# A change to a kernel

A Trainium2 kernel in raw Bass. Each change is traced through the code before it is run; then its result is given, and at the end why.

## The inputs

From the reference program:

~~~python
kernel_name = 'mk_vit_tower_d1_tok_img512_r4_bef040'
~~~

The reference program's inputs, by name, type and shape:

~~~text
x: float32 [128, 3, 224, 224]
L0_tok_W: float32 [128, 2352]
L0_tok_b: float32 [128]
L0_tok_class_token: float32 [1, 128]
L0_tok_pos_embed: float32 [65, 128]
L0_attn_W_ih: float32 [512, 128]
L0_attn_W_hh: float32 [512, 128]
L0_attn_b_ih: float32 [512]
L0_attn_b_hh: float32 [512]
L0_ffn_router_w: float32 [16, 128]
L0_ffn_router_b: float32 [16]
L0_ffn_w1: float32 [16, 512, 128]
L0_ffn_b1: float32 [16, 512]
L0_ffn_w2: float32 [16, 128, 512]
L0_ffn_b2: float32 [16, 128]
~~~

## The kernel

This version passes the check below. Parts that the changes do not touch are left out, as marked.

~~~python
from contextlib import ExitStack
import numpy as np
import concourse.bass as bass
from concourse import mybir
P = 128
B, C, IMG, GRID, HID = 128, 3, 224, 8, 128
PATCH = IMG // GRID
IN_D = C * PATCH * PATCH
T = GRID * GRID + 1
KC = IN_D // P
KREST = IN_D - KC * P
KBIAS = 64
KS = 8
E, FF = 16, 512
FC = FF // P
TOKENS = T * B
HALVES = 2
ROWS = HALVES * P
CAP = TOKENS + ROWS
TILES_B = (2 * TOKENS - E) // ROWS + E
ROW = HID + 2
EPS = 1e-5
W_SCALE = 1024.0
G_SCALE = 256.0
E_SCALE = 256.0
PIECE = 256
PIECES = E * 2 * FF // PIECE
# ... lines 28 to 40 stand in the diff
NP = 24
NO_ROW = float(1 << 20)
CHUNK = 6
BETWEEN, AHEAD_OF_END = 5, 3
FIRST_SPAN, SECOND_SPAN = 32, 48
CHUNKS = [(t, min(CHUNK, T - t)) for t in range(0, BETWEEN * CHUNK, CHUNK)]
CHUNKS += [(t, min(CHUNK, T - t)) for t in range(BETWEEN * CHUNK, T, CHUNK)]
NB = 4
FIRST_IN = EARLY + E
SECOND_IN = (2 * P * SECOND_SPAN - E) // ROWS + E
BACK_AT = 53
EVERY = 5
assert BETWEEN * CHUNK <= FIRST_SPAN and (BETWEEN + AHEAD_OF_END) * CHUNK <= SECOND_SPAN
assert (2 * P * FIRST_SPAN - E) // ROWS + E <= FIRST_IN
# ... lines 55 to 57 left out
def constants():
# ... lines 59 to 63 left out
    c[:, C_EBASE:C_TOK] = np.arange(E) * CAP
# ... lines 65 to 67 left out
    c[:, C_J] = ROWS * np.arange(P)
    return c
def tower(nc, x, w, w_rest, cls, pos, w_ih, w_hh, b_ih, b_hh, rw, rb, we, b1, b2, const, out):
# ... lines 71 to 73 left out
    with ctx:
# ... lines 75 to 78 left out
        sent = nc.dram_tensor("sent", [E * CAP + ROWS, ROW], F32, kind="Internal").ap()
# ... lines 80 to 105 left out
        late = ex_lo[:, E // 2:E, :, :].rearrange("p e m f -> p (e m f)").bitcast(F32)
# ... lines 107 to 159 left out
        tabj = sb("tabj", [P, 2, TILES_B])
        warm = sb("warm", [P, 1])
        diagonals = sb("diagonals", [P, 2, TILES_B])
        tabi = sb("tabi", [1, 2, TILES_B], I32)
        padi = sb("padi", [1, E], I32)
        pad = sb("pad", [P, HALVES, ROW])
# ... lines 166 to 173 left out
        xTs = [part(ROWS).bitcast(F16) for _ in range(2)]
        hhi = [part(FC * ROWS // 2).bitcast(F16) for _ in range(4)]
        hlo = [part(FC * ROWS // 2).bitcast(F16) for _ in range(4)]
# ... lines 177 to 189 left out
        def ps_in(j):
            return bank[6 if alternates(j, SINGLE_IN) else 0][:, 0:ROWS]
        def ps_down(j):
            return bank[4 if alternates(j, SINGLE_DOWN) else 1][:, 0:HALVES * HID]
        def ps_up(n, half):
            return bank[(3, 7, 2, 5)[2 * (n % 2) + half]]
        def ps_ranks(g, a, b):
            return (ps_rank[:, a * E:b * E] if ready(g) <= AHEAD else ps_logit[:, (UG + a) * E:(UG + b) * E])
# ... lines 198 to 228 left out
        pad_rows, pads = sem("pad_rows"), sem("pads")
        xt_in = [sem(f"xt_in{i}") for i in range(4)]
        b2_in = [sem(f"b2_in{i}") for i in range(4)]
        in_ps, in_hi, in_done = sem("in_ps"), sem("in_hi"), sem("in_done")
        up_ps, gelu_done, hhi_done, hlo_done = sem("up_ps"), sem("gelu_done"), sem("hhi_done"), sem("hlo_done")
        down_ps, y_done = sem("down_ps"), sem("y_done")
        tagged, dst_done = sem("tagged"), sem("dst_done")
        y_out = [sem(f"y_out{i}") for i in range(NO)]
        bk_in = [sem(f"bk_in{i}") for i in range(NB)]
        under, exp_done, gate_done = sem("under"), sem("exp_done"), sem("gate_done")
        add_a, add_b, scaled_second = sem("add_a"), sem("add_b"), sem("scaled_second")
        out_done = sem("out_done")
        N_FIRST, N_WEIGHTS, N_CONST = 2, 4, 3
# ... lines 242 to 254 stand in the diff
                eng.wait_ge(early_done, 2)
            if j == EARLY:
                eng.wait_ge(late_done, 2)
        def place(t):
            g = max(i for i in range(GROUPS) if STARTS[i] <= t)
            return g, t - STARTS[g]
        def quick(g):
            return SIZES[g] < UG
# ... lines 263 to 279 stand in the diff
            return ready(g) + (1 if g < THIN else 0)
        def token_at(slots, n):
            return next((t for t in range(max(n - 5, 0), min(n, T - 1) + 1) if slots(t) == n), -1)
        def send_slots():
            slots, n, room = {}, 0, 0
            for t in range(T):
                for choice in range(2):
# ... lines 287 to 298 stand in the diff
        def through(eng, s, t):
            eng.wait_ge(s, (t + 1))
        SOFTMAX = ((0, FIRST_SPAN, ready(3) + 4), (FIRST_SPAN, SECOND_SPAN, ready(5) + 2))
        LOADS = {**{BACK_AT + EVERY * m: m for m in range(BETWEEN)}, BACK_AT + 17: 5, BACK_AT + 21: 6, BACK_AT + 25: 7}
        STORES = {BACK_AT + EVERY * m + 9: m for m in range(BETWEEN)}
        SCALED = {BACK_AT + 2 + EVERY * m + k: (m, i) for m in range(BETWEEN)
                  for k, i in enumerate(((0,), (1,), (2,), (3,), (4, 5)))}
        ADDED = {BACK_AT + 4 + EVERY * m + k: (m, i) for m in range(BETWEEN)
                 for k, i in enumerate(((0, 1), (2, 3), (4, 5)))}
        SUMMED = {BACK_AT + 7 + EVERY * m + k: (m, k) for m in range(BETWEEN) for k in range(2)}
        def tiles_landed(eng, tiles):
# ... lines 310 to 316 left out
        def rows_of(region, row):
            return region[bass.ds(row, ROWS), :].rearrange("(p a) w -> p a w", a=HALVES)
# ... lines 319 to 324 left out
        def _(sp):
            at_row, at_expert, at_pad = (sp.alloc_register(name) for name in ("at_row", "at_expert", "at_pad"))
            def load_patches(t):
                q = (t - 1) % NX
                row = (t - 1) * IN_D
                here = x[bass.ds(row, KC * P), :].rearrange("(p c) b -> p c b", c=KC)
# ... lines 331 to 334 left out
                sp.dma_start(xraw[q][0:KREST, KC, :], x[bass.ds(row + KC * P, KREST), :]
# ... lines 336 to 342 left out
            def step(n):
                t = n + 6
                if 2 <= t <= T - 1:
                    if t <= NX:
                        sp.wait_ge(ones_in, t)
                    else:
                        sp.wait_ge(tok_done, (t - NX))
                        sp.wait_ge(lo_done, (t - NX))
                    load_patches(t)
                t = n + 4
                if 0 <= t <= T - 1:
                    if t >= NPOS:
                        through(sp, h0_done, t - NPOS)
                    sp.dma_start(posr[:, t % NPOS, :],
                                 pos[bass.ds(t, 1), :].rearrange("a h -> (a h)").partition_broadcast(P)
                                 ).then_inc(pos_in[t % NPOS], 16)
                if n == -4:
                    for dst, src in ((wih[:, :, :], w_ih), (whh[:, :, :], w_hh),
                                     (lbias[:, 0, :], b_ih), (lbias[:, 1, :], b_hh)):
                        sp.dma_start(dst, src).then_inc(weights_in, 16)
                if n == -3:
                    for dst, src in ((rws[:, :], rw), (rbs[:, :, :], rb.partition_broadcast(P)), (b1s[:, :], b1)):
                        sp.dma_start(dst, src).then_inc(const_in, 16)
                for piece in pieces_of(n + 2):
                    if piece >= NE:
                        through(sp, ex_lo_done, piece - NE)
                    sp.dma_start(ex_raw[:, piece % NE, :], we[:, bass.ds(piece * PIECE, PIECE)]
                                 ).then_inc(ex_in[piece % NE], 16)
# ... lines 371 to 383 stand in the diff
                    through(sp, add_b, m - NB)
                sp.dma_start(bk[m % NB][:, 0:2 * size, :], back.rearrange("(b r) h -> b r h", r=2 * T)
                             [:, 2 * t:2 * (t + size), :]).then_inc(bk_in[m % NB], 16)
            def store_out(m):
                t, size = CHUNKS[m]
                through(sp, add_b, m)
                sp.dma_start(out[:, t:t + size, :], h1[:, t:t + size, :]).then_inc(out_done, 16)
            def step_b(n):
                j = n + 3
                if 0 <= j <= TILES_B - 1:
                    if j == 0:
# ... lines 395 to 398 left out
                    if j == EARLY:
                        for t in range(T - NP, T):
                            rows_sent(sp, t)
                        sp.wait_ge(pads, 16 * (E + 1))
# ... lines 403 to 406 left out
                    sp.reg_load(at_row, tabi[0:1, 1, j:j + 1])
                    row = sp.snap(at_row, min_val=0, max_val=E * CAP)
                    sp.dma_start(xt[j % 4], rows_of(sent, row)).then_inc(xt_in[j % 4], 16)
                j = n + 1
                if 0 <= j <= TILES_B - 1:
# ... lines 412 to 416 left out
                    sp.reg_load(at_expert, tabi[0:1, 0, j:j + 1])
                    e = sp.snap(at_expert, min_val=0, max_val=E - 1)
# ... lines 419 to 423 left out
                if n in LOADS:
                    if LOADS[n] == 0:
                        sp.wait_ge(ex_lo_done, PIECES)
# ... lines 427 to 431 left out
            slots(step, step_b)
            store_out(BETWEEN)
            tiles_landed(sp, TILES_B)
# ... lines 435 to 440 left out
        def _(act):
# ... lines 442 to 459 left out
                act.activation(wih_hi[:, :, :], wih, ACT.Copy, scale=G_SCALE)
                act.activation(whh_hi[:, :, :], whh, ACT.Copy, scale=0.5 * G_SCALE)
                act.activation(tri16[:, :], cst[:, C_TRI:C_ONE], ACT.Copy)
                act.activation(ones16[:, :], cst[:, C_ONE:C_IOTA], ACT.Copy).then_inc(setup_act, 1)
            def step(n):
                if 0 <= n <= T - 1:
                    through(act, gates_ps, n)
                    if n == 0:
                        act.wait_ge(setup_dve, 4)
                    for g in range(4):
                        last = act.activation(gate[:, GATE_AT[g], :], ps_gate[n % 2][:, g * B:(g + 1) * B], ACT.Tanh,
                                              bias=lbias[:, 2, g:g + 1],
                                              scale=(1.0 if g == 2 else 0.5) / G_SCALE)
                    last.then_inc(gates_done, 1)
                t = token_at(transposes_y, n)
                if t >= 0:
                    through(act, yT_ps, t)
                    if t >= 2:
                        through(act, logit_ps, t - 2)
                    act.activation(ynT[:, t % 2, :], ps_T[:, P:2 * P], ACT.Copy).then_inc(yT_done, 1)
                t = n + 4
                halved = 1 <= t <= T - 1
                if halved:
                    patches_in(act, t)
                    if t <= 2:
                        act.wait_ge(x_head[t - 1], 16)
                    if t > 2:
                        act.wait_ge(tok_done, (t - 2))
                    split(t, 0, KS // 2)
                if 0 <= n <= T - 1:
                    through(act, c_done, n)
                    act.activation(tc[:, :], c2, ACT.Tanh, scale=0.5).then_inc(tc_done, 1)
                    if n == T - 1:
                        act.activation(warm[:, :], cst[:, C_ONE:C_ONE + 1], ACT.Gelu)
                if halved:
# ... lines 495 to 501 stand in the diff
                        rows_sent(act, t - NP)
                    act.activation(pay[:, t % NP, 0:HID], h1[:, t, :], ACT.Identity, bias=shift2[:, t % 2:t % 2 + 1],
                                   scale=rstd[:, 1:2]).then_inc(yn_done, 1)
                t = n + 2
                if 0 <= t <= T - 1:
                    through(act, xT_ps, t)
                    if t >= 2:
                        through(act, gates_ps, t - 2)
                    act.activation(xT_hi[:, t % 2, :], ps_T[:, 0:P], ACT.Copy).then_inc(xT_hi_done, 1)
                for p in pieces_of(n):
                    act.wait_ge(ex_in[p % NE], (p // NE + 1) * 16)
# ... lines 513 to 523 left out
            def scale_second(m, which):
                t, size = CHUNKS[m]
                act.wait_ge(bk_in[m % NB], 16 * (m // NB + 1))
                for i in which:
                    last = act.activation(bk[m % NB][:, 2 * i + 1, :], bk[m % NB][:, 2 * i + 1, :], ACT.Identity,
                                          scale=gates[:, 1, t + i:t + i + 1])
                if which[-1] == size - 1:
                    last.then_inc(scaled_second, 1)
            def gelu(n, half, e):
                act.wait_ge(up_ps, 2 * n + half + 1)
                up = ps_up(n, half)
                for i in range(2):
                    cols = slice(i * ROWS, (i + 1) * ROWS)
# ... lines 537 to 542 left out
                    through(act, down_ps, n - 4)
                act.activation(hhi[n % 4][:, half * 512:(half + 1) * 512], ps_up(n, half)[:, :],
                               ACT.Copy).then_inc(hhi_done, 1)
            def step_b(n):
                if 0 <= n <= TILES_B - 1:
                    tiles_planned(act, n)
                    act.reg_load(expert_of, tabi[0:1, 0, n:n + 1])
                    e = act.snap(expert_of, min_val=0, max_val=E - 1)
                    gelu(n, 0, e)
                if 0 <= n - 1 <= TILES_B - 1:
                    round_off(n - 1, 1)
# ... lines 554 to 564 stand in the diff
            act.wait_ge(gate_done, 6)
            for m in range(BETWEEN + AHEAD_OF_END, len(CHUNKS)):
                scale_second(m, range(CHUNKS[m][1]))
        @block.vector
        def _(dve):
            for q in range(NX):
                dve.memset(xraw[q][KBIAS // 2:KBIAS, KC, :], 0.0)
                dve.memset(xraw[q][KBIAS:KBIAS + 1, KC, :], 1.0).then_inc(ones_in, 1)
            dve.memset(c2, 0.0)
            dve.memset(h2_hi[:, 1, :], 0.0)
            dve.memset(h2_lo[:, 1, :], 0.0)
            dve.memset(pad[:, :, :], 0.0).then_inc(setup_dve, 1)
            dve.wait_ge(setup_dve, 1)
            dve.memset(pad[:, :, HID:HID + 1], NO_ROW)
# ... lines 579 to 582 left out
            def constants_in():
                dve.memset(sums[:, :, :], 0.0)
                dve.memset(clipped[:, :], 0.0)
                dve.memset(bases[:, 2 * E:], float(E * CAP)).then_inc(tabs_clear, 1)
# ... lines 587 to 603 left out
            def step(n):
# ... lines 605 to 609 left out
                for g in range(GROUPS):
                    if starting(g) == n:
                        route_logits(g, STARTS[g], SIZES[g])
# ... lines 613 to 638 left out
                if post:
                    through(dve, st2, t1)
                    ins = dve.bn_aggr(mv[:, 1, :], stats[:, 1, :])
                both = norms(n)
                if both:
                    ins.then_inc(moments, 1)
                    dve.wait_ge(moments, normed(n))
                    dve.tensor_scalar(veps[:, both], mv[:, both, 1], EPS, None, ALU.add).then_inc(veps_done, 1)
                if 0 <= n <= T - 1:
                    through(dve, gates_done, n)
                    dve.scalar_tensor_tensor(cab[:, :, :], gate[:, 0:2, :], 1.0, gate[:, 3:5, :], ALU.add,
# ... lines 650 to 656 stand in the diff
                                             ALU.mult).then_inc(shift_done, 1)
                if pre and post:
                    shift_of(t1)
                if pre:
                    dve.wait_ge(rstd_done, normed(n))
                    if t0 >= 2:
                        through(dve, xT_ps, t0 - 2)
                    dve.tensor_scalar(xn[:, t0 % 2, :], src0, mv[:, 0, 0:1], rstd[:, 0:1], ALU.subtract,
                                      ALU.mult).then_inc(xn_done, 1)
                if 0 <= n <= T - 1:
                    through(dve, tc_done, n)
                    dve.scalar_tensor_tensor(h2_hi[:, n % 2, :], gate[:, 2, :], 1.0, tc[:, :], ALU.add,
                                             ALU.mult).then_inc(h_hi_done, 1)
                    dve.scalar_tensor_tensor(h2[:, n % 2, :], gate[:, 2, :], 1.0, tc[:, :], ALU.add,
                                             ALU.mult).then_inc(h_done, 1)
                    through(dve, h_hi_done, n)
# ... lines 673 to 678 stand in the diff
                    shift_of(t)
                t = n + 4
                if 1 <= t <= T - 1:
                    q, r = (t - 1) % NX, (t - 1) % 2
                    dve.wait_ge(hi_done, t)
                    dve.tensor_tensor(xlo[r][:, :, :], xraw[q][:, 0:KS, :], xhi[r][:, :, :],
                                      ALU.subtract).then_inc(lo_done, 1)
                if n == -2:
                    constants_in()
                if n > T - 1:
                    routing(n)
                    rest_of_choice(n)
                if n == PLAN_B:
                    dve.wait_ge(r_dve, R * GROUPS)
                    dve.tensor_copy(padi[:, :], count[0:1, :]).then_inc(pad_rows, 1)
                if n == ready(3) + 1:
                    dve.wait_ge(r_dve, 3 * R + R_MASK + 2)
# ... lines 696 to 703 stand in the diff
            class Group:
                def __init__(self, g, t0, m, count):
                    self.g, self.m, self.count = g, m, count
                    self.L = lg[:, t0:t0 + m, :]
                    self.D, self.K, self.L2, self.iota = (
                        a[:, 0:m, :] for a in (below, cand, rest, cst[:, C_IOTA:C_EBASE].rearrange(
                            "p (t e) -> p t e", e=E)))
                    self.OH = [oh[:, k, 0:m, :] for k in range(2)]
                    self.most = [top[:, k, t0:t0 + m] for k in range(2)]
                    self.which = (tag[:, t0:t0 + m, 1], second[:, 0:m])
                def by(self, ins):
# ... lines 715 to 718 left out
                def wide(self, row):
                    return row.unsqueeze(2).to_broadcast([P, self.m, E])
                def find(self, k, q):
# ... lines 722 to 728 left out
                    def first():
# ... lines 730 to 732 left out
                    return most, less, candidates, first, mask
# ... lines 734 to 736 left out
                def both(self):
                    self.by(dve.tensor_tensor(mask16[:, 0:self.m, :], self.OH[0], self.OH[1], ALU.add))
                def choose(self, a, b):
                    steps = (*self.find(0, self.L), self.without_first, *self.find(1, self.L2), self.both)
                    assert len(steps) == R_MASK
                    for step in steps[a:b]:
                        if self.g >= 1 or self.count >= 1:
                            self.seen()
                        step()
# ... lines 746 to 763 left out
            def route_slots(g, t0, m):
# ... lines 765 to 772 left out
                assert r.count == R
            def rest_of_choice(n):
                for g in range(GROUPS):
                    k, steps = n - pieces_at(g), R_MASK // slots_taken(g)
                    if 0 <= k < slots_taken(g) and steps > THREE:
                        route_choice(g, STARTS[g], SIZES[g], k * steps + THREE, (k + 1) * steps)
            def routing(n):
                for g in range(GROUPS):
                    if ready(g) == n:
                        route_ranks(g, STARTS[g], SIZES[g])
                    if routed(g) == n:
                        route_slots(g, STARTS[g], SIZES[g])
                for g in range(GROUPS):
                    k, steps = n - pieces_at(g), R_MASK // slots_taken(g)
                    if 0 <= k < slots_taken(g):
                        route_choice(g, STARTS[g], SIZES[g], k * steps, k * steps + min(steps, THREE))
# ... lines 789 to 791 left out
            SHIFT = ROWS.bit_length() - 1
# ... lines 793 to 798 left out
            def tiles_of(row, late, more, less):
# ... lines 800 to 805 left out
                by(late, dve.tensor_copy(row, whole[:, 1, :]))
                seen(late)
            def whole_tiles(s, span):
                tiles_of(ceiled[:, span, :], False, ROWS - 1, cst[:, C_EBASE:C_TOK])
            def plan_piece(k, late):
                m = TILES_B - EARLY if late else EARLY
                j0 = EARLY if late else 0
# ... lines 813 to 824 left out
                if k == 0:
                    if late:
                        tiles_of(lengths[:, 2 * E:], late, ROWS - 1, base[2])
# ... lines 828 to 868 left out
                if k == 6:
# ... lines 870 to 876 left out
                    dve.tensor_scalar(tabi[:, 1, j0:j0 + m], tabj[0:1, 1, j0:j0 + m], float(E * CAP), None,
# ... lines 878 to 881 left out
                if k == 7:
                    by(late, dve.tensor_scalar(clipped[:, 1:], ends, float(EARLY * ROWS), None, ALU.min))
# ... lines 884 to 889 left out
                    seen(late)
                if k == 8:
                    by(late, dve.tensor_tensor(sums[:, 0, LEFT + E:LEFT + 2 * E], ceiled[:, 1, :], base[1],
                                               ALU.subtract))
                    seen(late)
                    by(late, dve.tensor_tensor(base[1], base[1], cst[:, C_EBASE:C_TOK], ALU.add))
                    by(late, dve.tensor_tensor(base[2], ceiled[:, 1, :], cst[:, C_EBASE:C_TOK], ALU.add))
                    seen(late)
            def remainder(n, half):
                dve.wait_ge(hhi_done, 2 * n + half + 1)
                cols = slice(half * 512, (half + 1) * 512)
# ... lines 901 to 906 stand in the diff
                    if j >= 2:
                        dve.wait_ge(up_ps, 2 * (j - 2) + 2)
                    dve.tensor_copy(xTs[j % 2][:, 0:ROWS], ps_in(j)).then_inc(in_hi, 1)
                j = n - 3
                if 0 <= j <= TILES_B - 1:
                    through(dve, down_ps, j)
                    dve.wait_ge(b2_in[j % 4], (j // 4 + 1) * 16)
                    if j >= NO:
                        dve.wait_ge(y_out[j % NO], j // NO * 16 * HALVES)
                    dve.scalar_tensor_tensor(yo[j % NO], ps_down(j).rearrange("p (a h) -> p a h", a=HALVES),
                                             1.0 / E_SCALE,
                                             b2r[:, j % 4, :].unsqueeze(1).to_broadcast([P, HALVES, HID]), ALU.mult,
                                             ALU.add).then_inc(y_done, 1)
                j = n + 1
                if 0 <= j <= TILES_B - 1:
# ... lines 922 to 927 stand in the diff
                if 0 <= n <= TILES_B - 1:
                    tiles_planned(dve, n)
                    dve.wait_ge(xt_in[n % 4], (n // 4 + 1) * 16)
                    if n >= NO:
                        dve.wait_ge(y_out[n % NO], n // NO * 16 * HALVES)
                    dve.scalar_tensor_tensor(dsti[n % NO], xt[n % 4][:, :, HID + 1], tabj[:, 0, n:n + 1],
                                             xt[n % 4][:, :, HID], ALU.not_equal, ALU.add).then_inc(dst_done, 1)
                if 0 <= j <= TILES_B - 1:
                    remainder(j, 1)
                if n == TILES_B // 2:
                    below_most(SECOND_SPAN, T)
                if 0 <= n - TILES_B // 2 - 2 <= 2:
                    gates_of(0, n - TILES_B // 2 - 2, 0, SECOND_SPAN)
# ... lines 941 to 967 left out
                for i in which:
                    ins = dve.scalar_tensor_tensor(h1[:, t + i, :], bk[m % NB][:, 2 * i, :],
                                                   gates[:, 0, t + i:t + i + 1], h1[:, t + i, :], ALU.mult, ALU.add)
                if which[-1] == size - 1:
                    ins.then_inc(add_a, 1)
            def add_second(m, a, b):
                t, size = CHUNKS[m]
                through(dve, add_a, m)
                through(dve, scaled_second, m)
                here = h1[:, t + a:t + b, :]
                ins = dve.tensor_tensor(here, here, bk[m % NB].rearrange("p (i k) h -> p i k h", k=2)[:, a:b, 1, :],
# ... lines 979 to 985 stand in the diff
                        gates_of(1, k, SECOND_SPAN, T)
                    dve.wait_ge(gate_done, 6)
                add_first(m, range(CHUNKS[m][1]))
                add_second(m, 0, CHUNKS[m][1])
        @block.gpsimd
        def _(pool):
            sends = send_slots()
            def step(n):
                for piece in pieces_of(n - 1):
                    through(pool, ex_hi_done, piece)
                    flat_hi = ex_hi[:, :, :, :].rearrange("p e m f -> p (e m f)")
                    flat_lo = ex_lo[:, :, :, :].rearrange("p e m f -> p (e m f)")
                    here = bass.ds(piece * PIECE, PIECE)
# ... lines 999 to 1005 stand in the diff
                        pool.wait_ge(r_dve, (g + 1) * R)
                        if g >= 4:
                            for k in range(STARTS[g - 4], STARTS[g - 3]):
                                rows_sent(pool, k)
                        m, a = SIZES[g], STARTS[g] % NP
                        pool.tensor_copy(slot_own[:, g % 4, :, 0:m], slotf[:, :, 0:m]).then_inc(ids_done, 1)
                        for k in range(STARTS[g], STARTS[g + 1]):
                            if k >= NP:
                                rows_sent(pool, k - NP)
# ... lines 1015 to 1021 stand in the diff
                        pool.wait_ge(ids_done, (g + 1))
                        through(pool, tagged, g)
                        through(pool, yn_done, t)
                    pool.indirect_dma_start(
# ... lines 1026 to 1032 stand in the diff
                if n - 1 >= 1:
                    through(pool, yn_done, n - 2)
                pool.tensor_tensor(rstd[:, both], veps[:, both],
                                   cst[:, C_POW:C_POW + 1].to_broadcast([P, both.stop - both.start]),
                                   ALU.pow).then_inc(rstd_done, 1)
            def step_b(n):
                j = n - 3
                if 0 <= j <= TILES_B - 1:
                    through(pool, dst_done, j)
                    through(pool, y_done, j)
                    for k in range(HALVES):
# ... lines 1044 to 1050 stand in the diff
            ident = cst[:, C_ID:C_TRI]
            def project(t, a, b):
                bank_of, q, r = ps_tok[t % 2][:, 0:HID], (t - 1) % NX, (t - 1) % 2
                for c in range(a, b):
                    if c < KS:
                        parts = [(l[r][:, c, :], w_[:, c, :]) for l, w_ in ((xhi, whi), (xhi, wlo), (xlo, whi))]
                    else:
                        rows = slice(0, P if c < KC else KBIAS + 1)
                        parts = [(xraw[q][rows, c, :], ws[rows, c - KS, :])]
                    for k, (l, w_) in enumerate(parts):
                        last = pe.matmul(bank_of, l, w_, start=(c == KS and k == 0), stop=(c == KS - 1 and k == 2))
                return last
            def step(n):
# ... lines 1064 to 1085 left out
                t = token_at(transposes_y, n)
# ... lines 1087 to 1096 left out
                if 0 <= t <= T - 1:
                    through(pe, xT_lo_done, t)
                    if t == 0:
                        pe.wait_ge(setup_act, 3)
                        pe.wait_ge(setup_dve, 6)
                    if t >= 2:
                        through(pe, gates_done, t - 2)
                    for g in range(4):
                        for k, (w_, r) in enumerate(((wih_hi, xT_hi), (wih_hi, xT_lo), (wih_lo, xT_hi))):
                            pe.matmul(ps_gate[t % 2][:, g * B:(g + 1) * B], w_[:, g, :], r[:, t % 2, :],
                                      start=(g == 0 and k == 0), stop=False, skip_group_check=True)
# ... lines 1108 to 1114 stand in the diff
                    for k in range(1, m + 1):
                        last = pe.matmul(ps_ranks(g, k, m + 1), ones16[:, :], mask16[:, 0:m + 1 - k, :],
# ... lines 1117 to 1123 stand in the diff
                    if 0 <= t <= T - 1:
                        if t == 0:
                            pe.wait_ge(first_in, 16 * N_FIRST)
                        through(pe, xn_done, t)
                        if t >= 4:
                            through(pe, yT_done, t - 4)
                        pe.transpose(ps_T[:, 0:P], xn[:, t % 2, :], ident).then_inc(xT_ps, 1)
                t = n + 3
                if 1 <= t <= T - 1:
                    for k in {1: (1, 2), 2: ()}.get(t, (t,)):
                        patches_in(pe, k)
# ... lines 1135 to 1141 left out
                        transpose_x()
                    pe.wait_ge(lo_done, t)
                    project(t, 0, KS).then_inc(tok_done, 1)
                if n < 0 or t > T - 1:
                    transpose_x()
                t = token_at(logits_at, n)
                if t >= 0:
                    through(pe, yT_done, t)
                    g, col = place(t)
                    if t == 0:
                        pe.wait_ge(const_in, 16 * N_CONST)
# ... lines 1153 to 1164 stand in the diff
                        m = TILES_B - EARLY if late else EARLY
                        pe.wait_ge(plan_diagonals, 2 + 2 * late)
                        for a in range(2):
                            last = pe.matmul(ps_plan[late][:, a * m:(a + 1) * m], cst[:, C_ONE:C_IOTA],
                                             diagonals[:, a, 0:m], start=(a == 0), stop=(a == 1),
                                             skip_group_check=True)
                        last.then_inc(plan_ps, 1)
            expert = [pe.alloc_register(f"expert{i}") for i in range(4)]
            def step_b(n):
                j = n + 1
                if 0 <= j <= TILES_B - 1:
# ... lines 1176 to 1178 left out
                    if previous(j, SINGLE_IN) is not None:
                        through(pe, in_done, previous(j, SINGLE_IN))
# ... lines 1181 to 1185 left out
                if 0 <= n <= TILES_B - 1:
                    tiles_planned(pe, n)
                    if n == 0:
                        pe.wait_ge(ex_lo_done, PIECES)
                    pe.reg_load(expert[n % 4], tabi[0:1, 0, n:n + 1])
                    e = pe.snap(expert[n % 4], min_val=0, max_val=E - 1)
                    through(pe, in_done, n)
                    x_hi, x_lo = xTs[n % 2][:, 0:ROWS], xTs[n % 2][:, ROWS:2 * ROWS]
                    for half in range(2):
# ... lines 1195 to 1198 left out
                        elif n == 0:
                            g = max(k for k in range(GROUPS) if ready(k) <= AHEAD)
# ... lines 1201 to 1204 left out
                        for i in range(2):
                            c = 2 * half + i
                            for k, (w_, r) in enumerate(((ex_hi, x_hi), (ex_hi, x_lo), (ex_lo, x_hi))):
                                w1 = w_[:, bass.ds(e, 1), 0, c * P:(c + 1) * P].rearrange("p a f -> p (a f)")
                                last = pe.matmul(ps_up(n, half)[:, i * ROWS:(i + 1) * ROWS], w1, r,
# ... lines 1210 to 1212 left out
                if 0 <= j <= TILES_B - 1:
                    e = pe.snap(expert[j % 4], min_val=0, max_val=E - 1)
                    pe.wait_ge(hlo_done, 2 * j + 2)
                    if previous(j, SINGLE_DOWN) is not None:
                        through(pe, y_done, previous(j, SINGLE_DOWN))
                    elif j > 0:
                        through(pe, h1_done, T - 1)
                        through(pe, yT_done, T - 1)
                    for c in range(FC):
                        for k, (h_, w_) in enumerate(((hhi, ex_hi), (hlo, ex_hi), (hhi, ex_lo))):
                            w2 = w_[:, bass.ds(e, 1), 1, c * HID:(c + 1) * HID].rearrange("p a f -> p (a f)")
                            for a in range(HALVES):
                                h = h_[j % 4][:, c * ROWS + a * P:c * ROWS + (a + 1) * P]
                                last = pe.matmul(ps_down(j)[:, a * HID:(a + 1) * HID], h, w2,
# ... lines 1227 to 1233 stand in the diff
    a = {k: np.asarray(v) for k, v in inputs.items()}
    def whole(v):
        return np.ascontiguousarray(v)
    x = a["x"].reshape(B, C, GRID, PATCH, GRID, PATCH).transpose(2, 4, 1, 3, 5, 0)
    w = a["L0_tok_W"].T
    w1 = a["L0_ffn_w1"].transpose(2, 0, 1)
    w2 = a["L0_ffn_w2"].reshape(E, HID, FC, P).transpose(3, 0, 2, 1)
    arrays = {
        "x": whole(x).reshape((T - 1) * IN_D, B),
        "w": whole(w[:KC * P]).reshape(P, KC, HID),
        "w_rest": whole(np.concatenate([w[KC * P:], np.zeros((KBIAS - KREST, HID), np.float32),
# ... lines 1245 to 1265 left out
~~~

## The check

Each version is built for the chip and then run in the instruction-level simulator with its race detector on. The run must end, and the outputs must be finite and agree with the reference within bounds. A version can fail by a data race, a semaphore race, a deadlock, NaN or inf, wrong values, a read of memory that it has not written, or a refusal by the build. The simulator fills memory that was never written with NaN and refuses most reads of bytes that still belong to an earlier tile. The race detector takes semaphore waits and drains, with what follows from them, as order. Queue order serves between TensorE's matmuls and transposes, except in the row-tile case below; on another engine it does not order a compute instruction's write after an earlier compute instruction's read, whatever the distance. It also counts as data races, when nothing orders them, two engines on one PSUM bank and 32-partition quadrant, reads included; two matmuls from different row tiles of one tiling mode into one bank and quadrant; and two Pool instructions in which different Q7 cores both read or both write the same 16 partitions, the cores being counted from each operand's start partition. A wait on an engine's compute instruction covers its earlier compute instructions. Most reads of SBUF or PSUM bytes last written under another tensor's name are refused, padding included.

## Change 1, to the kernel above

~~~diff
--- before.py
+++ after.py
@@ -28,13 +28,14 @@
 TWICE = 16
 NE = 7
 UG = 8
-SIZES = [8] * 6 + [6, 4, 4, 3]
+SIZES = [8] * 6 + [6, 4, 7]
 EARLY_GROUPS = 6
 THIN = 4
 THREE = 3
 EARLY = 32
 SINGLE_IN, SINGLE_DOWN = 16, 5
-AHEAD = 64
+END = T - 1
+AHEAD = END - 1
 assert EARLY <= -(-(2 * P * sum(SIZES[:EARLY_GROUPS]) - E * (ROWS - 1)) // ROWS)
 NX = 4
 NPOS = 4
@@ -242,13 +243,13 @@
         R_MASK, R = 12, 16
         GROUPS = len(SIZES)
         STARTS = np.cumsum([0] + SIZES).tolist()
-        def slots(step, tile, steps_first=False):
-            for n in range(-5, AHEAD + TILES_B + 4):
-                if n <= AHEAD or steps_first:
+        def slots(step, tile, first=END, ahead=AHEAD):
+            for n in range(-5, ahead + TILES_B + 4):
+                if n <= first:
                     step(n)
-                if n >= AHEAD - 3:
-                    tile(n - AHEAD)
-                if n > AHEAD and not steps_first:
+                if n >= ahead - 3:
+                    tile(n - ahead)
+                if n > first:
                     step(n)
         def tiles_planned(eng, j):
             if j == 0:
@@ -263,17 +264,19 @@
         def slot_of(t, usual, *late):
             return t + usual if t < T - len(late) else late[t - T + len(late)]
         def shifts(t):
-            return slot_of(t, 1, AHEAD + 2)
+            return slot_of(t, 1, END + 2)
+        def pays(t):
+            return slot_of(t, 1, END + 1, END + 2)
         def transposes_y(t):
-            return slot_of(t, 2, AHEAD + 2, AHEAD + 3)
+            return slot_of(t, 2, END + 2, END + 3)
         def logits_at(t):
-            return slot_of(t, 2, AHEAD + 3, AHEAD + 4)
+            return slot_of(t, 2, END + 3, END + 4)
         def starting(g):
             return logits_at(STARTS[g + 1] - 1) + 1
         def pieces_at(g):
-            return starting(g) + (1 if starting(g) >= AHEAD else 0)
+            return starting(g) + (1 if starting(g) >= END else 0)
         def slots_taken(g):
-            return 2 if quick(g) else 6 if g < THIN else 4
+            return 6 if g < THIN or starting(g) > END else 2 if quick(g) else 4
         def ready(g):
             return pieces_at(g) + slots_taken(g)
         def routed(g):
@@ -287,12 +290,13 @@
                     first = routed(place(t)[0]) + 1
                     if first > n or room == 0:
                         n = max(first, n + 1)
-                        room = 2 if n < PIECES - TWICE else 3 if n < AHEAD else 4
+                        room = 2 if n < PIECES - TWICE else 3 if n < END else 4 if n < ready(GROUPS - 1) else 1
                     slots.setdefault(n, []).append((t, choice))
                     room -= 1
             return slots
         PLAN_A, PLAN_B = ready(EARLY_GROUPS - 1), ready(GROUPS - 1)
-        assert PLAN_A + 7 <= AHEAD - 3 and PLAN_B + 8 <= AHEAD + EARLY - 3
+        PLAN_REST = END + 2
+        assert PLAN_A + 6 <= AHEAD - 3 and PLAN_REST + 2 <= PLAN_B and PLAN_B + 11 <= AHEAD + EARLY - 3
         def pieces_of(n):
             first = 2 * n if n < TWICE else n + TWICE
             return [p for p in range(first, first + (2 if n < TWICE else 1)) if 0 <= p <= PIECES - 1]
@@ -371,13 +375,13 @@
                 if n == 10:
                     sp.wait_ge(setup_dve, 2)
                     sp.dma_start(rows_of(sent, E * CAP), pad[:, :, :]).then_inc(pads, 16)
-                e = n - PLAN_B - 4
-                if 0 <= e <= E - 1:
-                    if e == 0:
-                        sp.wait_ge(pad_rows, 1)
-                    sp.reg_load(at_pad, padi[0:1, e:e + 1])
-                    row = sp.snap(at_pad, min_val=0, max_val=E * CAP - ROWS)
-                    sp.dma_start(rows_of(sent, row), pad[:, :, :]).then_inc(pads, 16)
+                for e in (2 * (n - PLAN_B - 2), 2 * (n - PLAN_B - 2) + 1):
+                    if 0 <= e <= E - 1:
+                        if e == 0:
+                            sp.wait_ge(pad_rows, 1)
+                        sp.reg_load(at_pad, padi[0:1, e:e + 1])
+                        row = sp.snap(at_pad, min_val=0, max_val=E * CAP - ROWS)
+                        sp.dma_start(rows_of(sent, row), pad[:, :, :]).then_inc(pads, 16)
             def load_back(m):
                 t, size = CHUNKS[m]
                 if m >= NB:
@@ -495,7 +499,7 @@
                     split(t, KS // 2, KS).then_inc(hi_done, 1)
                 if n == -2:
                     recurrent_weights()
-                t = token_at(shifts, n)
+                t = token_at(pays, n)
                 if t >= 0:
                     through(act, shift_done, t)
                     if t >= NP:
@@ -554,11 +558,11 @@
                 if 0 <= n <= TILES_B - 1:
                     gelu(n, 1, e)
                     round_off(n, 0)
-                if n in SCALED:
-                    if SCALED[n] == (0, (0,)):
+                if n + 1 in SCALED:
+                    if SCALED[n + 1] == (0, (0,)):
                         act.wait_ge(gate_done, 3)
-                    scale_second(*SCALED[n])
-            slots(step, step_b)
+                    scale_second(*SCALED[n + 1])
+            slots(step, step_b, ahead=END)
             for m in range(BETWEEN, BETWEEN + AHEAD_OF_END):
                 scale_second(m, range(CHUNKS[m][1]))
             exponents(2, SECOND_SPAN, T)
@@ -650,7 +654,8 @@
                                              ALU.mult).then_inc(cab_done, 1)
                     through(dve, cab_done, n)
                     dve.scalar_tensor_tensor(c2, cab[:, 0, :], 0.5, cab[:, 1, :], ALU.mult, ALU.add).then_inc(c_done, 1)
-                    routing(n)
+                    if n < AHEAD - 1:
+                        routing(n)
                 def shift_of(t):
                     dve.wait_ge(rstd_done, normed(t + 1))
                     dve.scalar_tensor_tensor(shift2[:, t % 2:t % 2 + 1], mv[:, 1, 0:1], -1.0, rstd[:, 1:2], ALU.mult,
@@ -673,6 +678,8 @@
                     through(dve, h_done, n)
                     dve.tensor_tensor(h2_lo[:, n % 2, :], h2[:, n % 2, :], h2_hi[:, n % 2, :],
                                       ALU.subtract).then_inc(h_lo_done, 1)
+                    if n >= AHEAD - 1:
+                        routing(n)
                     rest_of_choice(n)
                 t = token_at(shifts, n)
                 if t + 2 > T - 2:
@@ -696,8 +703,10 @@
                     whole_tiles(plan_a, 0)
                 for late in (False, True):
                     k = n - (PLAN_B if late else PLAN_A)
-                    if 0 <= k <= (6 if late else 8):
+                    if 0 <= k <= 6:
                         plan_piece(k, late)
+                if PLAN_REST <= n <= PLAN_REST + 1:
+                    plan_piece(7 + n - PLAN_REST, False)
                 for k, (t0, t1, at) in enumerate(SOFTMAX):
                     if n == at:
                         below_most(t0, t1)
@@ -901,6 +910,11 @@
                 dve.tensor_tensor(hlo[n % 4][:, cols], ps_up(n, half)[:, :], hhi[n % 4][:, cols],
                                   ALU.subtract).then_inc(hlo_done, 1)
             def step_b(n):
+                front(n)
+                if n == END - AHEAD:
+                    step(END + 1)
+                rest_of_tiles(n)
+            def front(n):
                 j = n + 1
                 if 0 <= j <= TILES_B - 1:
                     through(dve, in_ps, j)
@@ -922,6 +936,7 @@
                     through(dve, in_hi, j)
                     dve.tensor_tensor(xTs[j % 2][:, ROWS:2 * ROWS], ps_in(j), xTs[j % 2][:, 0:ROWS],
                                       ALU.subtract).then_inc(in_done, 1)
+            def rest_of_tiles(n):
                 j = n - 1
                 if 0 <= j <= TILES_B - 1:
                     remainder(j, 0)
@@ -979,7 +994,7 @@
                                         ALU.add)
                 if b == size:
                     ins.then_inc(add_b, 1)
-            slots(step, step_b)
+            slots(lambda n: step(n) if n != END + 1 else None, step_b)
             for m in range(BETWEEN, len(CHUNKS)):
                 if m == BETWEEN + AHEAD_OF_END:
                     for k in range(3):
@@ -999,7 +1014,7 @@
                     pool.tensor_tensor(flat_lo[:, here], ex_raw[:, piece % NE, :], flat_hi[:, here],
                                        ALU.subtract).then_inc(ex_lo_done, 1)
                 both = norms(n)
-                if both and n <= AHEAD:
+                if both and n <= END:
                     power(n, both)
                 for g in range(GROUPS):
                     if routed(g) + 1 == n:
@@ -1015,7 +1030,7 @@
                         pool.tensor_copy(pay[:, a:a + m, HID:ROW], tag[:, STARTS[g]:STARTS[g + 1], :]
                                          ).then_inc(tagged, 1)
                 for i, (t, choice) in enumerate(sends.get(n, ())):
-                    if both and n > AHEAD and i == 1:
+                    if both and n > END and i == 1:
                         power(n, both)
                     g, col = place(t)
                     if choice == 0:
@@ -1026,7 +1041,7 @@
                         sent, bass.IndirectOffsetOnAxis(ap=slot_own[:, g % 4, choice, col:col + 1], axis=0),
                         pay[:, t % NP, :], None, bounds_check=E * CAP - 1, oob_is_err=False
                     ).then_inc(sent_done[t % NP], 16)
-                if both and n > AHEAD and len(sends.get(n, ())) < 2:
+                if both and n > END and len(sends.get(n, ())) < 2:
                     power(n, both)
             def power(n, both):
                 pool.wait_ge(veps_done, normed(n))
@@ -1044,7 +1059,7 @@
                         pool.indirect_dma_start(back, bass.IndirectOffsetOnAxis(ap=dsti[j % NO][:, k:k + 1], axis=0),
                                                 yo[j % NO][:, k, :], None, bounds_check=2 * TOKENS - 1,
                                                 oob_is_err=False).then_inc(y_out[j % NO], 16)
-            slots(step, step_b, steps_first=True)
+            slots(step, step_b, first=END + TILES_B + 3)
         @block.tensor
         def _(pe):
             pe.wait_ge(setup_act, 1)
@@ -1108,7 +1123,7 @@
                 def rank_of(g):
                     m = SIZES[g]
                     pe.wait_ge(r_dve, g * R + R_MASK)
-                    if n > PLAN_A + 5 and n <= AHEAD:
+                    if n > PLAN_A + 5 and n <= END:
                         pe.wait_ge(plan_read, 1)
                     pe.matmul(ps_ranks(g, 0, m), tri16[:, :], mask16[:, 0:m, :], start=True, stop=False,
                               skip_group_check=True)
@@ -1117,7 +1132,7 @@
                                          start=False, stop=(k == m), skip_group_check=True)
                     last.then_inc(r_rank, 1)
                 for g in range(GROUPS):
-                    if ready(g) == n <= AHEAD:
+                    if ready(g) == n <= END:
                         rank_of(g)
                 def transpose_x():
                     t = n + 2
@@ -1153,12 +1168,12 @@
                     elif col == 0:
                         through(pe, r_logits, g - 1)
                     for k in range(GROUPS):
-                        if AHEAD < ready(k) < n:
+                        if END < ready(k) < n:
                             pe.wait_ge(r_dve, k * R + R_MASK + 2)
                     pe.matmul(ps_logits(col, col + 1), ynT[:, t % 2, :], rws[:, :], start=True,
                               stop=True).then_inc(logit_ps, 1)
                 for g in range(GROUPS):
-                    if ready(g) == n > AHEAD:
+                    if ready(g) == n > END:
                         rank_of(g)
                 for late in (False, True):
                     if n == (PLAN_B if late else PLAN_A) + 5:
@@ -1227,7 +1242,7 @@
                                                  start=(c == 0 and k == 0 and a == 0), stop=(c == FC - 1 and k == 2),
                                                  skip_group_check=True)
                     last.then_inc(down_ps, 1)
-            slots(step, step_b)
+            slots(step, step_b, first=END + 1)
 def kernel(**inputs):
     import concourse.bacc as bacc
     from concourse.bass_utils import run_bass_kernel_spmd as run
~~~

### Trace

1. The diff, hunk by hunk.
 - Constants: SIZES becomes 8×6, 6, 4, 7 (9 groups, not 10); END = 64; AHEAD = 63.
 - `slots` takes `first` and `ahead`, so each engine chooses its own step/tile order.
 - Slot tables: `pays` is new; `shifts`, `transposes_y`, `logits_at`, `pieces_at`, `slots_taken` use END; `room` changes; PLAN_REST and the asserts change.
 - SP: pad stores go two per slot from PLAN_B + 2 (`pads`, `pad_rows`, `padi`).
 - ScalarE: the pay rows use `pays` (`shift_done`, `yn_done`); `SCALED` is shifted by one; `slots(..., ahead=END)`.
 - VectorE: `routing` moves late in the last steps; plan pieces 7 and 8 go to PLAN_REST; `step_b` splits into `front`, one `step(END + 1)`, `rest_of_tiles`; the slot loop skips step 65.
 - Pool: END in the power tests; `first=END + TILES_B + 3`.
 - TensorE: END in the rank and logits tests; `first=END + 1`.

2. Numbers. T = 65, TILES_B = 16624 // 256 + 16 = 80. The SIZES sum is 48 + 17 = 65; STARTS = 0, 8, ..., 48, 54, 58, 65. `starting` gives 10, 18, 26, 34, 42, 50, 56, 60, and for group 8, logits_at(64) + 1 = 69. `pieces_at(8)` = 70, `slots_taken(8)` = 6, so `ready` = 16, 24, 32, 40, 46, 54, 58, 62, 76. PLAN_A = 54, PLAN_B = 76, PLAN_REST = 66. Asserts: 60 <= 60, 68 <= 76, 87 <= 92. All hold.

3. Does group 8's size fit `ps_ranks`? ready(8) = 76 > 63, so it uses `ps_logit[:, (UG + a) * E:(UG + b) * E]` with b up to 8: columns 128 to 256. Group 8's logits are 7 × 16 = 112 columns. They stay disjoint, within the span an 8-token group would need. Group 7, ready at 62, is still on the `ps_rank` side of `<= AHEAD`. Closed.

4. The pad stores: 16 of them, two per slot, n = 78 to 85. `padi` is written at n = PLAN_B = 76 with `.then_inc(pad_rows, 1)`, and SP waits for it at e = 0. The total on `pads` remains 16 × 17, as `sp.wait_ge(pads, 16 * (E + 1))` asks. That wait stands in SP tile n = 29 (j = 32), which is slot 92, after slot 85. Closed.

5. Slot order per engine. `slots` does `step` first for n <= first, else the tile first, with tile number n - ahead.
 - VectorE: ahead 63, first 64. Slot 64: step 64, then tile 1 (`front(1)`, step 65, `rest_of_tiles(1)`). Slot 65: tile 2, no step. Slot 66: tile 3, then step 66.
 - ScalarE: ahead 64, first 64. Slot 64: step 64, tile 0. Slot 65: tile 1, step 65. Slot 66: tile 2, step 66. Slot 67: tile 3, step 67.
 So a ScalarE tile now stands one slot later than the VectorE tile of the same number. Question: does a VectorE tile need a ScalarE tile that stands behind a ScalarE step needing a later VectorE step?

6. What a VectorE tile needs. `rest_of_tiles(n)` has j = n - 1 and runs `remainder(j, 0)` and `remainder(j, 1)`, each with `dve.wait_ge(hhi_done, 2 * n + half + 1)` for its own tile number. ScalarE raises `hhi_done` once per `round_off`. Tile n of ScalarE runs `round_off(n - 1, 1)` and `round_off(n, 0)`. The count after ScalarE tile 0 is 1, after tile 1 is 3, after tile 2 is 5; the sixth comes with `round_off(2, 1)` in tile 3.
 VectorE tile 1: `remainder(0, 1)` wants 2, from ScalarE tile 1. VectorE tile 2: `remainder(1, 1)` wants 4, from ScalarE tile 2. VectorE tile 3: `remainder(2, 1)` wants 6, from ScalarE tile 3.

7. Test slots 64 and 65. ScalarE must pass step 64 before tile 0; VectorE step 64 stands before its tile 1, so no cycle shows there. VectorE tile 1 waits in `rest_of_tiles(1)` for ScalarE tile 1, which precedes ScalarE step 65. VectorE tile 2 needs ScalarE tile 2, which stands behind ScalarE step 65. In that step `pays(63)` = 65, and `through(act, shift_done, 63)` wants 64 shifts; `shifts(63)` = 64, so VectorE step 64 supplied it. VectorE step 65 also ran inside tile 1. The inserted call covers this slot; no cycle.

8. Test slot 66. VectorE tile 3 precedes VectorE step 66, and its `remainder(2, 1)` waits for `hhi_done` >= 6, given by ScalarE tile 3 in slot 67. On ScalarE, step 66 stands between tile 2 and tile 3. There `token_at(pays, 66)` scans t = 61 to 64: `pays(64)` = late[1] = END + 2 = 66, so t = 64. `through(act, shift_done, t)` waits for `shift_done` >= 65.

9. Who gives the 65th shift? `shift_of` has one increment per call. The late call is `t = token_at(shifts, n)`, `if t + 2 > T - 2`, `shift_of(t)`; `shifts(64)` = END + 2 = 66. It stands in VectorE step 66. The other call, `if pre and post: shift_of(t1)`, serves the tokens with a later token still being normalised, t up to 61 by the complementary condition 64 > 63 at t = 62; the lines that set `pre` and `t1` are left out, yet nothing printed gives token 64 an earlier shift. VectorE step 66 is not run early: only `step(END + 1)` is pulled forward.

10. The cycle, then: VectorE tile 3 waits for ScalarE `round_off(2, 1)`; that follows ScalarE step 66 in its stream; step 66 waits for `shift_done` = 65; that is issued by VectorE step 66, behind VectorE tile 3. The Trainium skill (PSUM page) states that the ScalarE and VectorE queues are strict FIFO, so neither stream passes its blocked wait. In the old text both engines used ahead 64: VectorE tile 2 needed ScalarE tile 2, both before step 66, so this arc did not close.

11. Other places, briefly. `n + 1 in SCALED` on ScalarE matches the old slot numbers under ahead 64; its first key 55 gives tile 54. Pool with first 147 always steps first up to n = 146, and its `y_done` waits come in tiles. TensorE steps first through 65. Plan pieces 7 and 8 at VectorE steps 66 and 67 stand behind the block. None of these breaks the cycle.

12. Weighing. The blocked pair involves only counts and program order, so it holds on every schedule. No printed line shows a race or a bad read that must be met earlier. The forecast is a hang at VectorE tile 3 against ScalarE step 66, leaving `shift_done` at 64 and `hhi_done` at 5.

Verdict before the run: it deadlocks (chance of passing: 4 in 100).

### Result

The version deadlocked.

~~~text
DeadlockException: Deadlock detected!
simulate(): machine quiescent with 12 timeline(s) still parked — deadlock:
  Core 0: ACT waits for DVE, DVE waits for ACT.
  Core 0: ACT is stuck at I-3926 (EventSemaphore, just before kernel.py:507): shift_done (Sem128) is 64 and must be >= 65. DVE I-9710 (TensorScalarPtr, kernel.py:661) would add 1, but comes 1 instruction after I-9708, where DVE is stuck.
  Core 0: DVE is stuck at I-9708 (TensorTensor, kernel.py:910): hhi_done (Sem206) is 5 and must be >= 6. ACT I-3947 (Activation, kernel.py:548) would add 1, but comes 8 instructions after I-3926, where ACT is stuck; 154 more instructions would add to it.
  Core 0: SP is stuck at I-707 (TensorLoad, kernel.py:421): y_done (Sem209) is 1 and must be >= 2. DVE I-9724 (TensorScalarPtr, kernel.py:930) would add 1, but comes 10 instructions after I-9708, where DVE is stuck; 78 more instructions would add
~~~

## Trying a fix

Step 10 found this fault: ACT I-3926 wants shift_done 65, held at 64 by DVE step 66, while DVE I-9708 wants hhi_done 6, held at 5 behind ACT step 66. Step 66 must run before `rest_of_tiles(3)`, as `step(END + 1)` already does in tile 1.

~~~diff
--- before.py
+++ after.py
@@ -914,4 +914,6 @@
                 if n == END - AHEAD:
                     step(END + 1)
+                if n == END + 2 - AHEAD:
+                    step(END + 2)
                 rest_of_tiles(n)
             def front(n):
@@ -995,5 +997,5 @@
                 if b == size:
                     ins.then_inc(add_b, 1)
-            slots(lambda n: step(n) if n != END + 1 else None, step_b)
+            slots(lambda n: step(n) if n not in (END + 1, END + 2) else None, step_b)
             for m in range(BETWEEN, len(CHUNKS)):
                 if m == BETWEEN + AHEAD_OF_END:
~~~

Token 64's shift needs only Pool's power of step 65, which needs `yn_done` 64 from ScalarE step 65. Neither needs DVE tile 3's remainder, so `shift_done` reaches 65, ScalarE reaches its tile 3 and `hhi_done` reaches 6. Plan piece 7 moves along with step 66, still before piece 8. The chief risk is a later fault, hidden so far, in the shortened planning tail or a left-out line; a pass is more likely than not. Chance of passing: 77 in 100.

The patched version deadlocked.

~~~text
DeadlockException: Deadlock detected!
simulate(): machine quiescent with 9 timeline(s) still parked — deadlock:
  Core 0: PE waits for DVE, DVE waits for PE.
  Core 0: PE is stuck at I-19701 (Matmult, kernel.py:1201): plan_read (Sem188) is 1 and must be >= 2. DVE I-10042 (TensorCopy, kernel.py:880) would add 1, but comes 49 instructions after I-9957, where DVE is stuck.
  Core 0: DVE is stuck at I-9957 (EventSemaphore, just before kernel.py:925): in_ps (Sem201) is 17 and must be >= 18. PE I-19702 (Matmult, kernel.py:1201) would add 1, but comes 1 instruction after I-19701, where PE is stuck; 62 more instructions would add to it.
  Core 0: ACT is stuck at I-27503 (FusedRegOps, just before kernel.py:541): up_ps (Sem204) is 32 and must be >= 33. PE I-19729 (Matmult, kernel.py:1226) would add 1, but comes 14 instructions after I-19701, where PE is stuck; 127 more instructions would add to it.
[cut]
~~~

### A second try, on top of the first

The first fault is gone, and another that it hid now shows. PE wants `plan_read` 2 before the matmul for `in_ps` 18, so for tile 17. Likely this guards bank 6, which holds the late plan sums. DVE I-10042 in `plan_piece(6, True)` adds it at step PLAN_B + 6 = 82, after its tile 19. DVE waits in `front(16)`, slot 79, for that matmul. Moving PLAN_B from 72 to 76 set this off: step 78 came before tile 16, step 82 does not. The first use of bank 6 must fall in PE tile 20 or later, slot 83, so at j = 21. `SINGLE_IN` = 20 gives this with the parity kept, and the longer choice of group 8 stays. The message is cut after ACT's line.

~~~diff
--- before.py
+++ after.py
@@ -34,5 +34,5 @@
 THREE = 3
 EARLY = 32
-SINGLE_IN, SINGLE_DOWN = 16, 5
+SINGLE_IN, SINGLE_DOWN = 20, 5
 END = T - 1
 AHEAD = END - 1
~~~

Inputs 17 to 20 stay in bank 0, each waiting for `in_done` of the one before, as inputs 1 to 16 do. DVE can then reach step 82 and raise `plan_read` to 2 before `front(20)` needs bank 6. The risk lies in `alternates` and `previous`, which are left out, and in the sends, now one per slot up to about 90, against SP's tile at slot 92. The counts suggest a pass. Chance of passing: 80 in 100.

The patched version passed the check.

The pass confirms that both deadlocks are gone in the simulator; the patched version was not run on a chip. Each patch cures its fault by order or bank choice, with no wait loosened. Input 17, likely 19 too, gives up its alternate bank, and step 66 now stands before tile 3's remainders. Another place to mend is the 6 in `slots_taken`, which set PLAN_B to 76. Try 2 guessed at the left-out `alternates`, `previous` and line 880. That bank 6 holds the late plan sums is also inferred: the message shows the wait for `plan_read`, and the pass fits that reading, but the lines that place the late plan are left out.

## Why change 1 failed

The first rule is program order in the code, with the Trainium skill's strict FIFO queues for ScalarE and VectorE: a chip would hang as well. Before the change both engines ran tiles at offset 64, so a tile and a step of one slot stood in the same order on both.

The second rule: a bank lent to the late plan must be read out before the first tile that needs it. Before the change that read came in step 78 and tile 16 in slot 80, with no printed assert to keep them so. Merging the last two groups alone would have left PLAN_B at 72; `6 if g < THIN or starting(g) > END` moved it.

The trace in hindsight. The forecast was right, by the real cause of the first hang: steps 8 to 10 name both waits.

Step 11 missed the second hang, and "Closed" in step 4 covers only the pad stores: no step sets the end of the late plan, step 82, against the first tile on the plan's bank. That left-out lines hold this wait made it hard to see.

Step 11 is also false in one remark: `n + 1 in SCALED` does not match the old slot numbers. Key 55 stood in slot 64 + 55 = 119 before and stands in slot 64 + 54 = 118 now, the slot of VectorE tile 55 under AHEAD = 63. The forecast does not rest on it.

Step 9 rested on left-out lines for `pre` and `post`; the first message settles it, since the next `shift_done` increment lies one instruction past the stuck VectorE one. Step 3's room in `ps_logit` was not reached by the failing version; the patched version ran through group 8's ranks and passed.

To carry over. When one engine's tile loop is shifted against another's steps, list for each slot around the hand-over what each in-order engine runs first, and check every wait of a step against increments that the other engine issues after a tile. When a plan's start moves, check as well every tile that waits for the plan's end.
